# A change to a kernel

A Trainium2 kernel in raw Bass. Each change is traced through the code before it is run; then its result is given, and at the end why.

## The inputs

From the reference program:

~~~python
kernel_name = 'mk_adaln_ffn_d4_seqx_r4_4025f2'
~~~

The reference program's inputs, by name, type and shape:

~~~text
x: float32 [64, 64, 256]
fside_Bx1x1024x16_0: float32 [64, 1, 256, 16]
cond_1024: float32 [64, 256]
L0_cond_W: float32 [256, 256]
L0_cond_fc_bias: float32 [256]
L0_ffn_weight: float32 [256, 256]
L0_ffn_aux_weight1: float32 [256, 256]
L0_ffn_aux_weight2: float32 [256, 256]
L0_ffn_bias: float32 [256]
L1_cond_Wx: float32 [256, 1024]
L1_cond_Wh: float32 [256, 1024]
L1_cond_b: float32 [1024]
L1_ffn_W_r: float32 [256, 256]
L1_ffn_W_k: float32 [256, 256]
L1_ffn_W_v: float32 [256, 256]
L1_ffn_mu_r: float32 [256]
L1_ffn_mu_k: float32 [256]
L2_cond_Wx: float32 [256, 1024]
L2_cond_Wh: float32 [256, 1024]
L2_cond_b: float32 [1024]
L2_ffn_attn_mask: bool [1024, 1024]
L2_ffn_Wg: float32 [256, 16]
L2_ffn_Wq: float32 [16, 256, 64]
L2_ffn_bq: float32 [16, 64]
L2_ffn_Wkv: float32 [16, 256, 128]
L2_ffn_bkv: float32 [16, 128]
L2_ffn_Wo: float32 [16, 64, 256]
L2_ffn_bo: float32 [256]
L2_ffn_ln_g: float32 [256]
L2_ffn_ln_b: float32 [256]
L3_cond_W: float32 [256, 512]
L3_cond_b: float32 [256]
L3_cond_alpha: float32 [256]
L3_ffn_w_gate: float32 [1024, 256]
L3_ffn_w_up: float32 [1024, 256]
L3_ffn_w_down: float32 [256, 1024]
~~~

## The kernel

This version passes the check below. Parts that the changes do not touch are left out, as marked.

~~~python
from contextlib import ExitStack
import concourse.bass as bass
from concourse import mybir
F32 = mybir.dt.float32
F16 = mybir.dt.float16
BF16 = mybir.dt.bfloat16
U32 = mybir.dt.uint32
ACT = mybir.ActivationFunctionType
ALU = mybir.AluOpType
AX = mybir.AxisListType.X
P = 128
N = 64
T = 64
D = 256
KB = D // P
TOK = N * T
R = 16
GN = P // R
NG = N // GN
G4 = 4 * D
# ... lines 21 to 26 left out
NH = 16
# ... lines 28 to 32 left out
MAGIC = 12582912.0
HALF_AT = 1536.0
ROUND = MAGIC + 26112.0
EPS_LN = 1e-5
EPS_Q = 1e-5
NVEC = 34
NCON = 212
def build(nc, a, out):
    with ExitStack() as ctx:
# ... lines 42 to 50 left out
        area_x = sb("area_x", [P, 4 * CT * G4 * N // P])
        area_s = sb("area_s", [P, 7 * KB * D + 3584])
# ... lines 53 to 75 left out
        fwh, fwl = (half_words(area_w, 2 * WN + 3 * KB * D // 2 * j, 3 * KB * D // 2, 3, KB, D) for j in range(2))
        junk = area_w[:, 0:WN]
        wsm = view(area_s, 0, 7, KB, D)
        w0, wa, a1, a2 = (wsm[:, j] for j in range(4))
        work = view(area_s, 7 * KB * D, 3584)
# ... lines 81 to 83 left out
        p1t, mm0 = carve(0, KB, D), carve(512, KB, D)
# ... lines 85 to 87 left out
        lowu = view(area_x, KB * NG * P, NG, D)
        tnh = view(area_x, 4096, KB, 512)
        wabs = [view(area_x, 6144 + KB * D * j, KB, D) for j in range(2)]
# ... lines 91 to 105 left out
        zmask, ident, negiota = con[:, 0:GN], con[:, 8:136], con[:, 136:200]
# ... lines 107 to 135 left out
        bank = [ctx.enter_context(nc.psum_tensor(f"bank{j}", [P, 512], F32)) for j in range(8)]
        ld = {k: sem(f"loaded_{k}") for k in ("small", "wd", "w0", "w1", "wx0", "wx1", "wh0", "wh1")}
        ldg = [sem(f"loaded_group{g}") for g in range(NG)]
        S = {}
        def sg(name):
            if name not in S:
                S[name] = sem(name)
            return S[name]
# ... lines 144 to 151 left out
        PIECES = [(slice(0, D), 1), (slice(D, 2 * D), 0), (slice(2 * D, G4), 1)]
        def l0_pe(pe):
            def premultiply(dst, lhs, rhs):
                for j in range(KB):
                    for k in range(KB):
                        last = pe.matmul(dst[:, j * D:(j + 1) * D], lhs[:, k, j * P:(j + 1) * P], rhs[:, k, :],
# ... lines 158 to 218 left out
        def l0_dve(dve):
            dve.wait_ge(ld["small"], 64)
            for k in range(KB):
                dve.tensor_scalar(cb[:, k, :], cond[:, k, :], vec[:, FCB + k:FCB + k + 1], None, ALU.add)\
                   .then_inc(sg("init"), 1)
            dve.tensor_copy(identb[:], ident).then_inc(sg("init"), 1)
# ... lines 225 to 237 left out
            def add_row(g):
                for j in range(KB):
# ... lines 240 to 242 left out
                    dve.tensor_tensor(ypre[:, j, :].rearrange("p (t n) -> p t n", n=GN),
                                      bank[3 + 3 * j][:].rearrange("p (t n) -> p t n", n=GN),
                                      cb[:, j, g * GN:(g + 1) * GN].unsqueeze(1).to_broadcast([P, T, GN]),
                                      ALU.add).then_inc(sg("y_added"), 1)
            def residual(g):
                for j in range(KB):
                    dve.wait_ge(sg("f0_tanh"), 2 * g + j + 1)
                    dve.tensor_tensor(gcols(j, g), xin[:, g, j, :].rearrange("p (t n) -> p t n", n=GN),
                                      tnh[:, j, :].rearrange("p (t n) -> p t n", n=GN), ALU.add)\
# ... lines 252 to 289 left out
        def l0_act(act):
# ... lines 291 to 300 left out
            def f_sum(j):
                act.wait_ge(ld["w1"], 16)
                junk_free()
                out_ = junk[:, 0:KB * D] if j == 0 else flat3(wabs[j - 1])
                act.activation(out_, flat3(wsm[:, 4 + j]), ACT.Abs, accum_out=one(bd, FW + j)).then_inc(sg("abs"), 1)
            def w_sum(name, col):
                act.wait_ge(ld[name], 16)
                junk_free()
                act.activation(junk, flat3(rawv[name]), ACT.Abs, accum_out=one(bd, col)).then_inc(sg("abs"), 1)
# ... lines 310 to 357 left out
        def mix_bound(dve):
            dve.wait_ge(sg("abs"), 2)
            dve.tensor_tensor(bcol, muabs[:, 0:4], muabs[:, 4:8], ALU.add).then_inc(sg("bound"), 1)
            dve.wait_ge(sg("bound"), 1)
            dve.tensor_reduce(one(bd, MU), bcol, AX, ALU.max).then_inc(sg("bound"), 1)
        def key_bound(dve):
# ... lines 364 to 366 left out
            dve.tensor_reduce(one(bd, KQ), kbound, AX, ALU.max).then_inc(sg("bound"), 1)
            dve.tensor_tensor(kbsq, kbound, kbound, ALU.mult).then_inc(sg("bound"), 1)
        def sum_bounds(dve):
            dve.wait_ge(sg("bound_ps"), 2)
            dve.tensor_reduce(one(bd, VB), bank[7][:, 2:4], AX, ALU.max).then_inc(sg("bound"), 1)
            dve.wait_ge(sg("abs"), ABS_ALL)
            dve.tensor_reduce(one(bd, X1), xsum, AX, ALU.add).then_inc(sg("bound"), 1)
            dve.wait_ge(sg("bound"), 7)
            dve.tensor_scalar(one(bd, X1), one(bd, X1), 1.0, None, ALU.add).then_inc(sg("bound"), 1)
        def scales(dve):
# ... lines 377 to 383 left out
            done(dve.tensor_tensor(one(bd, X2), one(bd, X1), one(bd, VB), ALU.add), False)
# ... lines 385 to 387 left out
            done(dve.reciprocal(rc, pw))
# ... lines 389 to 397 left out
            done(dve.reciprocal(sc[:, 14:16], mh), False)
# ... lines 399 to 410 left out
            done(dve.tensor_reduce(mx[:, 4:5], vec[:, LNG:LNG + KB], AX, ALU.max, apply_absolute_value=True), False)
            done(dve.tensor_reduce(mx[:, 5:6], vec[:, LNB:LNB + KB], AX, ALU.max, apply_absolute_value=True))
            done(dve.scalar_tensor_tensor(mx[:, 6:7], mx[:, 4:5], D ** 0.5, mx[:, 5:6], ALU.mult, ALU.add))
            done(dve.scalar_tensor_tensor(mx[:, 3:4], one(pw, X2), 2.0, mx[:, 6:7], ALU.mult, ALU.add))
# ... lines 415 to 500 left out
        def wave_pe(pe):
# ... lines 502 to 550 left out
            def slot(q):
                st = stages(q)
                for s in range(CT):
# ... lines 554 to 564 left out
                    if st["F"] is not None and s in (0, 1):
                        f_part("kr"[s], st["F"])
# ... lines 567 to 646 left out
        def wave_dve(dve):
# ... lines 648 to 652 left out
            def cell(l, c, s):
# ... lines 654 to 656 left out
                dve.scalar_tensor_tensor(mi[l], g[:, 0:2, :], 1.0, g[:, 2:4, :], ALU.add, ALU.mult)\
                   .then_inc(sg(f"own{l}"), 1)
                dve.wait_ge(sg(f"tanhB{l}"), t + 1)
                dve.scalar_tensor_tensor(mf[l], g[:, 4:6, :], 1.0, cel[l][:], ALU.add, ALU.mult)\
                   .then_inc(sg(f"own{l}"), 1)
                dve.wait_ge(sg(f"own{l}"), 2 * t + 2)
                dve.scalar_tensor_tensor(cel[l][:], mf[l], 0.5, mi[l], ALU.mult, ALU.add)\
                   .then_inc(sg(f"cell{l}"), 1)
            def state(l, c, s):
# ... lines 666 to 670 left out
                dve.scalar_tensor_tensor(ht, g[:, 6:8, :].rearrange("p k (a n) -> p k a n", a=1), 1.0, as4(tc[l]),
                                         ALU.add, ALU.mult).then_inc(sg(f"state{l}"), 1)
# ... lines 673 to 684 left out
            def mix(name, c, k):
# ... lines 686 to 688 left out
                dve.scalar_tensor_tensor(xmix[j][:, k, :], dms[:, k, :], vec[:, m + k:m + k + 1],
                                         step_tokens(k, CT * c), ALU.mult, ALU.add).then_inc(sg("mixed"), 1)
# ... lines 691 to 699 left out
            def gate_v(c):
                dve.wait_ge(sg("f_done"), 3 * c + F_AT["v"])
                dve.wait_ge(sg("r_tanh"), c + 1)
                dve.scalar_tensor_tensor(flat3(vg), flat3(rg), 1.0, bank[2][:], ALU.add, ALU.mult)\
                   .then_inc(sg("v_gated"), 1)
            def residual(c):
                dve.wait_ge(sg("v_gated"), c + 1)
                dve.scalar_tensor_tensor(tokens(c), vg, s_v, tokens(c), ALU.mult, ALU.add).then_inc(sg("x2_done"), 1)
# ... lines 708 to 758 left out
        htok = h1[:].rearrange("p k t n -> p (k t n)")[:, 0:NT * D].rearrange("p (u d) -> p u d", d=D)
        wqkv = view(area_w, 0, NH, KB, 3 * DH)
        wo = area_h[:].bitcast(F32)[:, 0:NH // 2 * D].rearrange("p (m d) -> p m d", m=NH // 2)
# ... lines 762 to 780 left out
        aok = [view(area_q, 6144 + D * j, D) for j in range(4)]
# ... lines 782 to 795 left out
        def turned(pe, g):
# ... lines 797 to 801 left out
            for k in range(KB):
                for s in range(2):
                    mm = pe.transpose(o[:, k, :, s, :], htok[:, 2 * g + s, k * P:(k + 1) * P], ident)
            mm.then_inc(sg("yn_t"), 1)
        def back(dve, g):
            dve.wait_ge(sg("yn_t"), g + 1)
            for k in range(KB):
                o = res[:, k, CC * g:CC * (g + 1)]
                dve.scalar_tensor_tensor(o, bank[TURN_BANK[g]][:, k * CC:(k + 1) * CC], vec[:, LNG + k:LNG + k + 1], o,
                                         ALU.mult, ALU.add).then_inc(sg("x3_done"), 1)
# ... lines 812 to 848 left out
        def turn(pe, g):
# ... lines 850 to 856 left out
            for s in range(2):
                u = 2 * g + s
                for k in range(KB):
                    mm = pe.transpose(bank[g % 3][:, s * D + k * P:s * D + (k + 1) * P],
                                      h2[:, k, 2 * u:2 * u + 2, :], ident)
# ... lines 862 to 868 left out
        def l2_pe(pe):
            for g in range(EARLY_ROUTER, NT // 4):
                router(pe, g)
            for g in range(NT // 4):
                pe.wait_ge(sg("lg_copied"), g + 1)
                for i in range(4 * g, 4 * g + 4):
                    mm = pe.transpose(bank[3][:, i * NH:(i + 1) * NH], lgt[:, i * P:(i + 1) * P], ident[0:NH, 0:NH])
# ... lines 876 to 880 left out
            for q in range(NT // 2):
                pe.transpose(bank[4 + q // 4][:, (q % 4) * P:(q % 4 + 1) * P],
                             prep[:, 2 * q:2 * q + 2], ident).then_inc(sg("pt_done"), 1)
            for g in range(NT // 2):
# ... lines 885 to 890 left out
                for s in range(2):
                    mm = pe.transpose(bank[g % 2][:, s * P:(s + 1) * P], gtb[:, 2 * g + s], ident)
# ... lines 893 to 899 left out
            for m in range(NP_):
                for cc in range(2):
# ... lines 902 to 904 left out
                    for c in range(2):
                        for j in range(2):
                            h = 2 * m + j
                            col = (2 * cc + c) * NH + h
                            for k in range(KB):
                                mm = pe.matmul(bank[4 + n % 4][64 * j:64 * j + 64, c * 192:(c + 1) * 192],
                                               hgt[:, k, col:NT * P:64], wqkv[:, h, k, :],
# ... lines 912 to 914 left out
            pe.transpose(bank[0][:, 0:P], att, ident).then_inc(sg("att_t"), 1)
            pe.wait_ge(sg("pt_norm"), 2)
            pe.transpose(bank[1][:, 0:P], pt, ident).then_inc(sg("att_t"), 1)
            pe.wait_ge(sg("ld_wo"), 16)
            def turn_av(m):
# ... lines 920 to 922 left out
                for c in range(CAP):
                    for j in range(2):
                        mm = pe.matmul(bank[2 + m % 2][64 * j:64 * j + 64, c * N:(c + 1) * N], av[:, m, c, :],
                                       ident[:, 64 * j:64 * j + 64], start=True, stop=True)
# ... lines 927 to 940 left out
            for u in range(NT + 2):
                if u < NT:
                    if u >= 4:
                        pe.wait_ge(sg("aok"), u - 3)
                    for k in range(KB):
                        mm = pe.transpose(bank[4 + u % 4][:, k * P:(k + 1) * P], aot[:, k, u * P:(u + 1) * P], ident)
                    mm.then_inc(sg("ao_t"), 1)
                if u >= 2:
# ... lines 949 to 952 left out
                    pe.matmul(bank[v % 4][:, 0:D], gtb[:, v], aok[v % 4], start=True, stop=True)\
# ... lines 954 to 966 left out
        def l2_act(act):
# ... lines 968 to 1003 left out
            for u in range(NT):
# ... lines 1005 to 1007 left out
                act.copy(aok[u % 4], bank[4 + u % 4][:, 0:D]).then_inc(sg("aok"), 1)
# ... lines 1009 to 1029 left out
        def l2_dve(dve):
            b4 = bank[3][:].rearrange("p (i h) -> p i h", h=NH)
            dve.wait_ge(sg("lg_ps"), NT // 4 + 1)
            dve.tensor_reduce(lmax, b4, AX, ALU.max).then_inc(sg("dv"), 1)
# ... lines 1034 to 1037 left out
            dve.tensor_reduce(lsum, lgs, AX, ALU.add).then_inc(sg("dv"), 1)
            dve.wait_ge(sg("dv"), 2)
            dve.reciprocal(lrec, lsum).then_inc(sg("dv"), 1)
# ... lines 1041 to 1064 left out
            dve.tensor_reduce(sel, f8[:, :, 0:CAP], AX, ALU.add).then_inc(sg("dv"), 1)
            dve.wait_ge(sg("dv"), 5)
            for j in range(2):
                dve.tensor_scalar(sel2[:, :, j], sel, inhalf[:, j:j + 1], offhalf[:, j:j + 1], ALU.mult, ALU.add)\
# ... lines 1069 to 1081 left out
            for n in range(2 * NP_):
                m, cc = n // 2, n % 2
                dve.wait_ge(sg("qkv_ps"), n + 1)
                dve.tensor_tensor(qkv[:, m, 2 * cc:2 * cc + 2, :],
                                  bank[4 + n % 4][:, 0:384].rearrange("p (c x) -> p c x", c=2),
                                  bqkv[:, m].unsqueeze(1).to_broadcast([P, 2, 3 * DH]), ALU.add)\
# ... lines 1088 to 1092 left out
            dve.tensor_reduce(amax, bank[0][:, 0:P].rearrange("p (j t) -> p j t", j=2), AX, ALU.max)\
# ... lines 1094 to 1097 left out
            dve.reciprocal(arec, asum).then_inc(sg("dv"), 1)
# ... lines 1099 to 1105 left out
            for m in range(NP_):
# ... lines 1107 to 1110 left out
                dve.tensor_reduce(av[:, m], prod[m % 2].rearrange("p (i d j) -> p i d j", i=CAP, d=DH),
                                  AX, ALU.add).then_inc(sg("av"), 1)
            w3_split(dve)
            for u in range(NT):
# ... lines 1115 to 1119 left out
                dve.tensor_tensor(htok[:, u], bank[u % 4][:, 0:D], htok[:, u], ALU.add).then_inc(sg("y"), 1)
# ... lines 1121 to 1129 left out
            dve.tensor_scalar(rstd, mv[:, :, 1], EPS_LN, None, ALU.add).then_inc(sg("moments"), 1)
            dve.wait_ge(sg("act_out"), 4)
            dve.reciprocal(rstd, rstd).then_inc(sg("moments"), 1)
# ... lines 1133 to 1147 left out
        def scores(dve, m):
            dve.wait_ge(sg("prod"), m + 1)
            dve.tensor_reduce(att[:, 16 * m:16 * m + 16].rearrange("p (i j) -> p i j", i=CAP),
                              prod[m % 2].rearrange("p (i j d) -> p i j d", i=CAP, j=CAP), AX, ALU.add)\
# ... lines 1152 to 1174 left out
        h3 = [view(area_x, 256 * j, KB, 2, N) for j in range(2)]
# ... lines 1176 to 1182 left out
        xq = [view(area_x, 1152 + 256 * j, D) for j in range(2)]
        xqt = narrow(BF16, area_x, 1664, 128, KB, P)
        scal = view(area_x, 1792, 2, NT)
        kap, ko = scal[:, 0], scal[:, 1]
        gsc, usc = view(area_x, 1856, 2), view(area_x, 1858, 2)
        sg_ = [view(area_x, 2048 + 512 * j, 512) for j in range(2)]
        u2 = [view(area_x, 3072 + 1024 * j, INNER) for j in range(2)]
        aq = [view(area_x, 5120 + 1024 * j, INNER) for j in range(2)]
        aqt = [narrow(BF16, area_s, 4608 + 512 * j, 512, IB, P) for j in range(2)]
        ot = [view(area_s, 6144 + 256 * j, D) for j in range(2)]
        w3h, w3z = (g0[j][:].rearrange("p b n -> p (b n)").rearrange("p (k m) -> p k m", k=KB) for j in range(2))
        w3hi, w3lo = (narrow(F16, area_s, 6656 + 256 * j, 256, KB, D) for j in range(2))
# ... lines 1195 to 1204 left out
        wzhi, wzlo = (narrow(F16, area_s, 5632 + 256 * j, 256, KB, D) for j in range(2))
# ... lines 1206 to 1224 left out
        def w3_prepare(dve):
            dve.wait_ge(sg("ld_w3"), 32)
            for j, v in enumerate((w3h.rearrange("p k m -> p (k m)"), w3z.rearrange("p k m -> p (k m)"),
                                   vec[:, B3:B3 + KB])):
                dve.tensor_reduce(mx[:, j:j + 1], v, AX, ALU.max, apply_absolute_value=True).then_inc(sg("wpmax"), 1)
        def w3_split(dve):
# ... lines 1231 to 1240 left out
            done(dve.reciprocal(rtop, top))
# ... lines 1242 to 1245 left out
            done(dve.tensor_reduce(s_g3, lim, AX, ALU.min))
            done(dve.tensor_scalar(s_wh3, s_g3, 1.0 / HS, None, ALU.mult), False)
            done(dve.scalar_tensor_tensor(s_wz3, s_g3, 2.0 ** -13, top[:, 3:4], ALU.mult, ALU.mult), False)
            done(dve.reciprocal(ginv, s_g3))
# ... lines 1250 to 1259 left out
            dve.tensor_scalar(leak[:], vec[:, ALPHA:ALPHA + KB], -1.0, 1.0, ALU.mult, ALU.add).then_inc(sg("w3_own"), 1)
            dve.wait_ge(sg("w3_own"), W3_OWN)
            for k in range(KB):
                dve.tensor_scalar(leakt[:, k, :], cond[:, k, :], 0.0, leak[:, k:k + 1], ALU.mult, ALU.add)\
# ... lines 1264 to 1269 left out
        def quant_weights(dve):
            dve.wait_ge(sg("wsum_all"), 1)
            dve.tensor_scalar(winv, wsum, 1.0 / (D * INNER), EPS_Q, ALU.mult, ALU.max).then_inc(sg("wst"), 1)
            dve.wait_ge(sg("wst"), 1)
            dve.reciprocal(wscale, winv).then_inc(sg("wst"), 1)
            dve.tensor_scalar(winvo, winv[:, 2:3], 1.0 / 127.0, None, ALU.mult).then_inc(sg("wst"), 1)
            dve.memset(ceps, EPS_Q).then_inc(sg("wst"), 1)
# ... lines 1277 to 1286 left out
        def quant_store(act, j):
            act.wait_ge(sg("ao_ps"), KB * NP_)
            act.wait_ge(sg("wq_clip"), j + 1)
            act.activation(wq_[j], raw[j], ACT.Identity, bias=nmagic).then_inc(sg("wq"), 1)
        def l3_slots(eng, slot):
            for i in range(DEEP):
                slot(i)
            with eng.Fori(0, (NT - 2 - DEEP) // 2) as e:
                for p in range(2):
                    slot(2 * e + DEEP + p, p)
            for i in range(NT - 2, NT + DEEP):
                slot(i)
        def tiles(i):
            t = dict({n: i - v for n, v in LAG.items()}, S=i, Z=i + 1)
            return t if not isinstance(i, int) else {n: v if 0 <= v < NT else None for n, v in t.items()}
        def from_second(t):
            return not isinstance(t, int) or t >= 1
        def from_third(t):
            return not isinstance(t, int) or t >= 2
        def l3_pe(pe):
            sums = lambda b, s: bank[s][:, b * N:(b + 1) * N]
            def zw_product(t, s):
                if isinstance(t, int):
                    pe.wait_ge(sg("z_lo"), groups_upto(t))
                if from_third(t):
                    pe.wait_ge(sg("tg3"), t - 1)
                flat = lambda x: x.rearrange("p k n -> p (k n)")
                pe.matmul(bank[s][:, 0:KB * N], identb[:], flat(bias3[0]), start=True, stop=False)
                pe.matmul(bank[s][:, 0:KB * N], identb[:], flat(bias3[1]), start=False, stop=False)
                for w, half in ((wzhi, 0), (wzlo, 0), (wzhi, 1)):
                    for b in range(KB):
                        for k in range(KB):
                            pe.matmul(sums(b, s), w[:, k, b * P:(b + 1) * P], zsp[:, half, k, bass.ds(t * N, N)],
                                      start=False, stop=False)
            def step(t, s):
                if first(t):
                    for b in range(KB):
                        for k in range(KB):
                            mm = pe.matmul(sums(b, s), w3h[:, k, b * P:(b + 1) * P], cond[:, k, :],
                                           start=False, stop=(b == KB - 1 and k == KB - 1))
                    mm.then_inc(sg("g3"), 1)
                    return
                pe.wait_ge(sg("s3_lo"), 2 * t - 1)
                for w in (w3hi, w3lo):
                    for b in range(KB):
                        for k in range(KB):
                            pe.matmul(sums(b, s), w[:, k, b * P:(b + 1) * P], shi3[:, k, :], start=False, stop=False)
                pe.wait_ge(sg("s3_lo"), 2 * t)
                for b in range(KB):
                    for k in range(KB):
                        mm = pe.matmul(sums(b, s), w3hi[:, k, b * P:(b + 1) * P], slo3[:, k, :],
                                       start=False, stop=(b == KB - 1 and k == KB - 1))
                mm.then_inc(sg("g3"), 1)
            pe.wait_ge(sg("w3_own"), W3_OWN + KB)
            zw_product(0, 0)
            def gate_up(c, half):
                if first(c):
                    pe.wait_ge(sg("x3_done"), KB * (8 if half == 0 else 9))
                if from_second(c):
                    pe.wait_ge(sg("u2"), 2 * c + half - 1)
                for bk, w in ((4 + 2 * half, wgq), (5 + 2 * half, wuq)):
                    for k in range(KB):
                        mm = pe.matmul(bank[bk][:], xqt[:, k, :], w[:, k, half * 512:half * 512 + 512],
                                       start=(k == 0), stop=(k == KB - 1))
                mm.then_inc(sg("gu"), 1)
            def slot(i, par=None):
                par = i % 2 if par is None else par
                st = tiles(i)
                live = st["S"] is not None
                f, c, a_, d = st["F1"], st["F2"], st["A"], st["F3"]
                if live:
                    step(2 * i, 0)
                    zw_product(2 * i + 1, 1)
                for g in listed(TURN, i, 0):
                    turned(pe, g)
                if c is not None:
                    if live:
                        pe.wait_ge(sg("tg3"), 2 * i + 1)
                    pe.wait_ge(sg("xq"), c + 1)
                    for k in range(KB):
# ... lines 1367 to 1372 stand in the diff
                    pe.wait_ge(sg("aq"), 2 * a_ + 2)
                    if st["X4"] is not None:
                        pe.wait_ge(sg("x4"), st["X4"] + 1)
# ... lines 1376 to 1399 stand in the diff
                    pe.wait_ge(sg("aqt"), 2 * d + 2)
                    for b in range(IB):
                        mm = pe.matmul(bank[1][:, D:2 * D], aqt[par][:, b, :], wdq[:, b, :],
                                       start=(b == 0), stop=(b == IB - 1))
                    mm.then_inc(sg("f3_ps"), 1)
                if c is not None:
                    gate_up(c, 1)
                if d is not None:
                    pe.wait_ge(sg("ot"), d + 1)
                    if a_ is not None:
                        pe.wait_ge(sg("aqt"), 2 * a_ + 2)
                    else:
                        pe.wait_ge(sg("x4"), st["X4"] + 1)
                    for k in range(KB):
                        mm = pe.transpose(bank[3][:, k * P:(k + 1) * P], ot[par][:, k * P:(k + 1) * P], ident)
                    mm.then_inc(sg("f4_t"), 1)
            l3_slots(pe, slot)
        def l3_act(act):
            act.preload_act_table(ACT.Silu)
            act.wait_ge(sg("w3_own"), W3_OWN)
            def gate(t, s):
                act.wait_ge(sg("g3"), t + 1)
                act.activation(tg3.rearrange("p k n -> p (k n)"), bank[s][:, 0:KB * N], ACT.Tanh, scale=ginv)\
                   .then_inc(sg("tg3"), 1)
            def state(t, par, s):
                act.wait_ge(sg("pre4"), 2 * t + 2)
                act.activation(h3[par][:, :, s, :], pre4, ACT.Tanh).then_inc(sg("h3"), 1)
            def silu(c, par, half):
                act.wait_ge(sg("gu"), 2 * c + half + 1)
                if from_second(c):
                    act.wait_ge(sg("u2"), 2 * c + half - 1)
                act.activation(sg_[half], bank[4 + 2 * half][:], ACT.Silu, scale=gsc[:, par:par + 1])\
                   .then_inc(sg("silu"), 1)
            def aqt_copy(c, par, half):
                act.wait_ge(sg("f3_t"), c + 1)
                h = slice(half * IB // 2, (half + 1) * IB // 2)
                act.activation(aqt[par][:, h, :].rearrange("p k m -> p (k m)"),
                               bankh[3][:, half * 512:half * 512 + 512], ACT.Identity, bias=nround)\
                   .then_inc(sg("aqt"), 1)
            def scaled(q, par, half):
                act.wait_ge(sg("qs"), q + 1)
                if half == 0 and from_third(q):
                    act.wait_ge(sg("f3_t"), q - 1)
                h = slice(half * 512, half * 512 + 512)
                act.activation(aq[par][:, h], u2[par][:, h], ACT.Identity, bias=pround, scale=usc[:, par:par + 1])\
                   .then_inc(sg("aq"), 1)
            def down_scaled(i, par, c):
                act.wait_ge(sg("f3_ps"), c + 1)
                act.wait_ge(sg("ko"), c + 1)
                if from_third(c):
                    act.wait_ge(sg("f4_t"), c - 1)
                act.activation(ot[par], bank[1][:, D:2 * D], ACT.Identity, scale=ko[:, bass.ds(c, 1)])\
                   .then_inc(sg("ot"), 1)
            def slot(i, par=None):
                par = i % 2 if par is None else par
                st = tiles(i)
                live = st["S"] is not None
                c, u, q, a_ = st["F2"], st["U"], st["Q"], st["A"]
                if live:
                    gate(2 * i, 0)
                splits = listed(SPLIT, i, 0)
                for g in splits[:1]:
                    z_high(act, g)
                if u is not None:
                    silu(u, 1 - par, 1)
                if c is not None:
                    act.wait_ge(sg("f2_t"), c + 1)
                    act.activation(xqt.rearrange("p k m -> p (k m)"), bankh[0][:, 2 * P:4 * P], ACT.Identity,
                                   bias=nround).then_inc(sg("xqt"), 1)
                if live:
                    state(2 * i, par, 0)
                for g in splits[1:]:
                    z_high(act, g)
                for g in listed(NORM, i, 0):
# ... lines 1474 to 1487 stand in the diff
                    z_high(act, g)
                for g in listed(NORM, i, 1):
# ... lines 1490 to 1497 stand in the diff
        def l3_dve(dve):
            def mix_gate(t):
                if isinstance(t, int):
                    dve.wait_ge(sg("x3_done"), KB * groups_upto(t))
                dve.wait_ge(sg("tg3"), t + 1)
                dve.scalar_tensor_tensor(gz, tg3, 1.0, res[:, :, bass.ds(t * N, N)], ALU.add, ALU.mult)\
                   .then_inc(sg("pre4"), 1)
            def mix_leak(t):
                dve.wait_ge(sg("pre4"), 2 * t + 1)
                dve.wait_ge(sg("hl"), t + 1)
                dve.scalar_tensor_tensor(pre4, gz, 0.5, hl, ALU.mult, ALU.add).then_inc(sg("pre4"), 1)
            def split(t, par, s):
                dve.wait_ge(sg("h3"), t + 1)
                dve.tensor_scalar(shi3, h3[par][:, :, s, :], HS, None, ALU.mult).then_inc(sg("s3_lo"), 1)
                dve.wait_ge(sg("s3_lo"), 2 * t + 1)
                dve.scalar_tensor_tensor(slo3, h3[par][:, :, s, :], HS, shi3, ALU.mult, ALU.subtract)\
                   .then_inc(sg("s3_lo"), 1)
            col = lambda x, i: x[:, bass.ds(i, 1)]
            kmax, ks, kr = (kx_[:, j:j + 1] for j in range(3))
            qmax, qv, qr = (qa[:, j:j + 1] for j in range(3))
            def largest(u, par):
                dve.wait_ge(sg("u2"), 2 * u + 2)
                dve.tensor_reduce(qmax, u2[par], AX, ALU.max, apply_absolute_value=True).then_inc(sg("q_own"), 1)
            def gated(c, par, half):
                dve.wait_ge(sg("silu"), 2 * c + half + 1)
                if half == 0 and from_third(c):
                    dve.wait_ge(sg("aq"), 2 * c - 2)
                dve.tensor_tensor(u2[par][:, half * 512:half * 512 + 512], sg_[half], bank[5 + 2 * half][:],
                                  ALU.mult).then_inc(sg("u2"), 1)
            def slot(i, par=None):
                par = i % 2 if par is None else par
# ... lines 1529 to 1550 stand in the diff
                    back(dve, g)
# ... lines 1552 to 1591 stand in the diff
            pool.partition_all_reduce(mx[:, 0:4], mx[:, 0:4], P, bass.bass_isa.ReduceOp.max).then_inc(sg("wmax"), 1)
            pool.wait_ge(sg("init"), 7)
            pool.wait_ge(sg("wsum"), 3)
            pool.partition_all_reduce(wsum, wsum, P, bass.bass_isa.ReduceOp.add).then_inc(sg("wsum_all"), 1)
            pool.wait_ge(sg("w3_own"), W3_OWN + KB)
            pool.wait_ge(sg("ao_t"), NT)
            pool.tensor_tensor(hl, cond[:], leakt[:], ALU.mult).then_inc(sg("hl"), 1)
            def keep(t, par, s):
                pool.wait_ge(sg("s3_lo"), 2 * t + 2)
                pool.tensor_tensor(hl, h3[par][:, :, s, :], leakt[:], ALU.mult).then_inc(sg("hl"), 1)
            def slot(i, par=None):
                par = i % 2 if par is None else par
                st = tiles(i)
                for s in range(2):
                    if st["S"] is not None:
                        keep(2 * i + s, par, s)
            l3_slots(pool, slot)
        @block.sync
        def _(sp):
            for tile, name in ((vec, "vec"), (con, "con"), (cond, "cond"), (wg, "wg")):
                sp.dma_start(tile[:], a[name]).then_inc(ld["small"], 16)
            def group(g):
                sp.dma_start(xin[:, g], a["xt"][:, g]).then_inc(ldg[g], 16)
                sp.dma_start(area_x[:, 0:4096].rearrange("p (v y) -> p v y", v=2)[:, :, g * D:(g + 1) * D],
                             a["low"][:, g]).then_inc(ldg[g], 16)
            def raw_weight(name):
                sp.dma_start(rawv[name], a[name]).then_inc(ld[name], 16)
            group(0)
            sp.dma_start(wsm[:, 0:1], a["wsm"][:, 0:1]).then_inc(ld["wd"], 16)
            sp.dma_start(wsm[:, 1:4], a["wsm"][:, 1:4]).then_inc(ld["w0"], 16)
            group(1)
            group(2)
            sp.dma_start(wsm[:, 4:7], a["wsm"][:, 4:7]).then_inc(ld["w1"], 16)
            group(3)
            raw_weight("wh0")
            raw_weight("wx0")
            group(4)
            raw_weight("wh1")
            raw_weight("wx1")
            for g in range(5, NG):
                group(g)
            l3_loads(sp)
            l2_loads(sp)
            l3_raw_loads(sp)
            l3_store(sp)
        @block.gpsimd
        def _(pool):
            pool.wait_ge(sg("bound"), 8)
            pool.wait_ge(sg("abs"), ABS_ALL)
            pool.partition_all_reduce(bd[:, 0:NB], bd[:, 0:NB], P, bass.bass_isa.ReduceOp.max)\
                .then_inc(sg("bounds_all"), 1)
            l2_pool(pool)
            l3_pool(pool)
        @block.tensor
        def _(pe):
            l0_pe(pe)
            wave_pe(pe)
            l2_pe(pe)
            l3_pe(pe)
        @block.scalar
        def _(act):
            l0_act(act)
            wave_act(act)
            l2_act(act)
            l3_act(act)
        @block.vector
        def _(dve):
            l0_dve(dve)
            wave_dve(dve)
            l2_dve(dve)
            l3_dve(dve)
def blocks(np, w):
    return np.ascontiguousarray(w.reshape(-1, P, w.shape[1]).transpose(1, 0, 2))
def constants(np):
    p = np.arange(P)[:, None]
    half = (p // 64 == np.arange(2)[None]).astype(np.float32)
    return np.concatenate([
        (p // R == np.arange(GN)[None]).astype(np.float32) / (D * R),
        np.eye(P, dtype=np.float32),
        np.broadcast_to(-np.arange(N, dtype=np.float32), (P, N)),
        (p // NH % CAP == np.arange(CAP)[None]).astype(np.float32),
        half, 5.0 * (1.0 - half),
        np.tile(np.float32([MAGIC, -MAGIC, ROUND, -HALF_AT]), (P, 1))], 1).astype(np.float32)
def lay_out(i):
    import numpy as np
    i = {k: np.asarray(v) for k, v in i.items()}
    gates = np.r_[0:D, 3 * D:4 * D, D:3 * D]
    fs = i["fside_Bx1x1024x16_0"][:, 0]
    cols = lambda v: v.reshape(-1, P).T
    a = {
# ... lines 1682 to 1686 left out
        "low": np.ascontiguousarray(np.stack([
            fs.transpose(1, 0, 2).reshape(KB, P, NG, P).transpose(1, 2, 0, 3).reshape(P, NG, D),
            blocks(np, fs.transpose(0, 2, 1).reshape(N * R, D))], 2)),
# ... lines 1690 to 1703 left out
    a["wo"] = np.ascontiguousarray(i["L2_ffn_Wo"].reshape(NH // 2, P, D).transpose(1, 0, 2))
    w3 = i["L3_cond_W"]
    a["w3"] = np.ascontiguousarray(np.stack([blocks(np, w3[:, :D].T), blocks(np, w3[:, D:].T)], 1))
# ... lines 1707 to 1709 left out
def kernel(**inputs):
# ... lines 1711 to 1718 left out
    return r.results[0]["out_xt"].reshape(P, KB, T, N).transpose(3, 2, 1, 0).reshape(N, T, D)
~~~

## The check

Each version is built for the chip and then run in the instruction-level simulator with its race detector on. The run must end, and the outputs must be finite and agree with the reference within bounds. A version can fail by a data race, a semaphore race, a deadlock, NaN or inf, wrong values, a read of memory that it has not written, or a refusal by the build. The simulator fills memory that was never written with NaN and refuses most reads of bytes that still belong to an earlier tile. The race detector takes semaphore waits and drains, with what follows from them, as order. Queue order serves between TensorE's matmuls and transposes, except in the row-tile case below; on another engine it does not order a compute instruction's write after an earlier compute instruction's read, whatever the distance. It also counts as data races, when nothing orders them, two engines on one PSUM bank and 32-partition quadrant, reads included; two matmuls from different row tiles of one tiling mode into one bank and quadrant; and two Pool instructions in which different Q7 cores both read or both write the same 16 partitions, the cores being counted from each operand's start partition. A wait on an engine's compute instruction covers its earlier compute instructions. Most reads of SBUF or PSUM bytes last written under another tensor's name are refused, padding included.

## Change 1, to the kernel above

~~~diff
--- before.py
+++ after.py
@@ -1367,6 +1367,13 @@
                         mm = pe.transpose(bankh[0][:, 2 * P + k * P:2 * P + (k + 1) * P],
                                           low_half(xq[par][:, k * P:(k + 1) * P]), identb[:])
                     mm.then_inc(sg("f2_t"), 1)
+                if f is not None:
+                    if c is not None:
+                        pe.wait_ge(sg("xq"), c + 1)
+                    pe.wait_ge(sg("h3"), 2 * f + 2)
+                    for k in range(KB):
+                        mm = pe.transpose(bank[2][:, k * P:(k + 1) * P], h3[1 - par][:, k], ident)
+                    mm.then_inc(sg("f1_t"), 1)
                 if a_ is not None:
                     if first(a_):
                         pe.wait_ge(sg("x3_done"), KB * (NT // 2))
@@ -1376,24 +1383,17 @@
                     for b in range(IB):
                         mm = pe.transpose(bankh[3][:, b * P:(b + 1) * P], low_half(aq[1 - par][:, b * P:(b + 1) * P]), identb[:])
                     mm.then_inc(sg("f3_t"), 1)
-                if f is not None:
-                    if c is not None:
-                        pe.wait_ge(sg("xq"), c + 1)
-                    pe.wait_ge(sg("h3"), 2 * f + 2)
-                    for k in range(KB):
-                        mm = pe.transpose(bank[2][:, k * P:(k + 1) * P], h3[1 - par][:, k], ident)
-                    mm.then_inc(sg("f1_t"), 1)
+                if c is not None:
+                    pe.wait_ge(sg("xqt"), c + 1)
+                    gate_up(c, 0)
+                if live:
+                    step(2 * i + 1, 1)
                 if st["Z"] is not None:
                     if c is not None:
                         pe.wait_ge(sg("xqt"), c + 1)
                     zw_product(2 * i + 2, 0)
-                if live:
-                    step(2 * i + 1, 1)
                 for g in listed(TURN, i, 1):
                     turned(pe, g)
-                if c is not None:
-                    pe.wait_ge(sg("xqt"), c + 1)
-                    gate_up(c, 0)
                 if d is not None:
                     if live:
                         pe.wait_ge(sg("tg3"), 2 * i + 2)
@@ -1474,14 +1474,17 @@
                     normed(act, g)
                 if a_ is not None:
                     aqt_copy(a_, 1 - par, 0)
-                    aqt_copy(a_, 1 - par, 1)
+                if q is not None:
+                    scaled(q, par, 0)
                 if live:
                     gate(2 * i + 1, 1)
                 splits = listed(SPLIT, i, 1)
                 for g in splits[:1]:
                     z_high(act, g)
                 if q is not None:
-                    scaled(q, par, 0)
+                    scaled(q, par, 1)
+                if a_ is not None:
+                    aqt_copy(a_, 1 - par, 1)
                 if live:
                     state(2 * i + 1, par, 1)
                 for g in splits[1:]:
@@ -1490,8 +1493,6 @@
                     normed(act, g)
                 if st["F3"] is not None:
                     down_scaled(i, par, st["F3"])
-                if q is not None:
-                    scaled(q, par, 1)
                 if c is not None:
                     silu(c, par, 0)
             l3_slots(act, slot)
@@ -1529,22 +1530,35 @@
                 st = tiles(i)
                 live = st["S"] is not None
                 c, q, f, u = st["X4"], st["Q"], st["F1"], st["U"]
-                if q is not None:
-                    dve.wait_ge(sg("q_own"), 3 * q + 1)
-                    dve.tensor_scalar(qv, qmax, col(kap, q), EPS_Q, ALU.mult, ALU.max).then_inc(sg("q_own"), 1)
                 if c is not None:
                     dve.wait_ge(sg("f4_t"), c + 1)
                     r_ = res[:, :, bass.ds(c * P, P)]
                     dve.tensor_tensor(r_, bank[3][:, 0:D].rearrange("p (k x) -> p k x", k=KB), r_, ALU.add)\
                        .then_inc(sg("x4"), 1)
+                if u is not None:
+                    gated(u, 1 - par, 0)
+                if q is not None:
+                    dve.wait_ge(sg("q_own"), 3 * q + 1)
+                    dve.tensor_scalar(qv, qmax, col(kap, q), EPS_Q, ALU.mult, ALU.max).then_inc(sg("q_own"), 1)
+                if live:
+                    mix_gate(2 * i)
+                    mix_leak(2 * i)
                 if q is not None:
                     dve.wait_ge(sg("q_own"), 3 * q + 2)
                     dve.reciprocal(qr, qv).then_inc(sg("q_own"), 1)
-                if live:
-                    mix_gate(2 * i)
-                    mix_leak(2 * i)
-                if u is not None:
-                    gated(u, 1 - par, 0)
+                if f is not None:
+                    dve.wait_ge(sg("f1_t"), f + 1)
+                    dve.tensor_reduce(kmax, bank[2][:, 0:D], AX, ALU.max, apply_absolute_value=True)\
+                       .then_inc(sg("f1_own"), 1)
+                    dve.wait_ge(sg("f1_own"), 3 * f + 1)
+                    dve.tensor_scalar(ks, kmax, EPS_Q, 1.0 / 127.0, ALU.max, ALU.mult).then_inc(sg("f1_own"), 1)
+                if q is not None:
+                    dve.wait_ge(sg("q_own"), 3 * q + 3)
+                    dve.tensor_scalar(usc[:, par:par + 1], qr, col(kap, q), 127.0, ALU.mult, ALU.mult)\
+                       .then_inc(sg("qs"), 1)
+                if f is not None:
+                    dve.wait_ge(sg("f1_own"), 3 * f + 2)
+                    dve.reciprocal(kr, ks).then_inc(sg("f1_own"), 1)
                 if live:
                     split(2 * i, par, 0)
                 for g in listed(TURN, i, 0):
@@ -1552,40 +1566,26 @@
                 for g in listed(SPLIT, i, 0):
                     z_low(dve, g)
                 if f is not None:
-                    dve.wait_ge(sg("f1_t"), f + 1)
-                    dve.tensor_reduce(kmax, bank[2][:, 0:D], AX, ALU.max, apply_absolute_value=True)\
-                       .then_inc(sg("f1_own"), 1)
-                if q is not None:
-                    dve.wait_ge(sg("q_own"), 3 * q + 3)
-                    dve.tensor_scalar(usc[:, par:par + 1], qr, col(kap, q), 127.0, ALU.mult, ALU.mult)\
-                       .then_inc(sg("qs"), 1)
-                if f is not None:
-                    dve.wait_ge(sg("f1_own"), 3 * f + 1)
-                    dve.tensor_scalar(ks, kmax, EPS_Q, 1.0 / 127.0, ALU.max, ALU.mult).then_inc(sg("f1_own"), 1)
-                if u is not None:
-                    gated(u, 1 - par, 1)
-                if f is not None:
                     dve.wait_ge(sg("f1_own"), 3 * f + 2)
                     dve.tensor_scalar(gsc[:, 1 - par:2 - par], winv[:, 0:1], ks, None, ALU.mult)
                     dve.tensor_scalar(col(kap, f), winv[:, 1:2], ks, None, ALU.mult)
-                    dve.wait_ge(sg("f1_own"), 3 * f + 2)
-                    dve.reciprocal(kr, ks).then_inc(sg("f1_own"), 1)
+                    dve.wait_ge(sg("f1_own"), 3 * f + 3)
+                    dve.tensor_scalar(xq[1 - par], bank[2][:, 0:D], kr, ROUND, ALU.mult, ALU.add).then_inc(sg("xq"), 1)
+                if u is not None:
+                    gated(u, 1 - par, 1)
                 if live:
                     mix_gate(2 * i + 1)
                     mix_leak(2 * i + 1)
-                if f is not None:
-                    dve.wait_ge(sg("f1_own"), 3 * f + 3)
-                    dve.tensor_scalar(xq[1 - par], bank[2][:, 0:D], kr, ROUND, ALU.mult, ALU.add).then_inc(sg("xq"), 1)
                 if q is not None:
                     dve.tensor_scalar(col(ko, q), qv, winvo, None, ALU.mult).then_inc(sg("ko"), 1)
+                if u is not None:
+                    largest(u, 1 - par)
                 if live:
                     split(2 * i + 1, par, 1)
                 for g in listed(TURN, i, 1):
                     back(dve, g)
                 for g in listed(SPLIT, i, 1):
                     z_low(dve, g)
-                if u is not None:
-                    largest(u, 1 - par)
             l3_slots(dve, slot)
         def l3_pool(pool):
             pool.wait_ge(sg("wpmax"), 3)
~~~

### Trace

1. Hunks in order.
 - PE, first two hunks: the F1 transposes (bank 2, `f1_t`) move ahead of the A transposes (bank 3). `gate_up(c, 0)` (banks 4, 5) and `step(2 * i + 1, 1)` (bank 1) move ahead of `zw_product(2 * i + 2, 0)` (bank 0) and of the second `turned`.
 - ACT: `scaled(q, par, 0)` moves before `gate(2 * i + 1, 1)`, `aqt_copy(a_, 1 - par, 1)` to after it, and `scaled(q, par, 1)` up to between those two (`aq`, `aqt`).
 - DVE: the x4 add and `gated(u, ., 0)` come first. The F1 reduce, `ks`, `usc` and `kr` move before `split(2 * i)`. `gsc`, `kap` and `xq` now precede `gated(u, ., 1)`, and `largest` precedes the second split.

2. Lags. The `LAG` line is left out. F1 reads `h3[1 - par]` and writes `xq[1 - par]`, and F2 reads `xq[par]`. With two buffers, tile i of S gives F1=i-1 and F2=i-2. `silu(u, 1 - par, 1)` has odd lag and follows F2, so U=i-3; a lag of 5 would read a replaced `gsc` column. In the same way Q=i-4, A=i-5, F3=i-6, X4=i-7.

3. PE banks. Is bank 0 safe with `zw_product(2 * i + 2, 0)` later? It keeps `xqt >= c + 1` and, from `from_third`, `tg3 >= 2 * i + 1`, so both ACT reads of bank 0 are done. Bank 1: the down product waits `tg3 >= 2 * i + 2`, and the next slot's bank 1 write follows PE's `ot >= d + 1`. Bank 2: the F1 transposes wait `xq >= c + 1`, which is DVE's last read. Bank 3: `x4` stands before the A transposes, and `aqt >= 2 * a_ + 2` before F4. These close. The F2 transposes clear bank 0's bits (the Trainium skill's PSUM page says a 2-byte transpose does so), but `step(2 * i, 0)` has been read and the next group has not begun.

4. Does a middle slot, i=10, deadlock? PE reaches `gate_up(8, 0)` needing `u2 >= 15`, which is `gated(7, ., 0)`. That now stands early on DVE and waits `silu >= 15` from ACT's slot 9. `step(21, 1)` needs `s3_lo >= 42` from `split(20)`; DVE reaches that after `f1_t >= 10`, which PE posts earlier, and `h3 >= 21` comes from ACT before `aqt_copy`. `scaled(6, 0)` needs `qs >= 7`, issued before that split. `gate(21, 1)` then has `g3`. No cycle.

5. First trip of `gate_up(0, 0)`, i=2: `x3_done >= 16` now stands before `turned` for (2,1). The contents of `TURN` are left out, so whether group 7 is turned by then cannot be closed.

6. DVE scratch. `usc` overwrites a column read by `scaled(q-2)`. `gated(u, ., 0)` waits `aq >= 2u-2 = 2q`, covering it; in the last Q slot the previous slot's gate covers it. `kr` keeps its `3 * f + 2` wait and `xq` its `3 * f + 3` wait. `largest` still waits `u2 >= 2 * u + 2`. Counts agree.

7. `gsc`. The write is `dve.tensor_scalar(gsc[:, 1 - par:2 - par], winv[:, 0:1], ks, ...)`. The reader is `silu(u, 1 - par, 1)` with `scale=gsc[:, par:par + 1]`, where the helper's `par` is the caller's `1 - par`: the same column, in the same slot. What puts the write after that read? Formerly `gated(u, 1 - par, 1)` came first, with `dve.wait_ge(sg("silu"), 2 * c + half + 1)`. That wait now follows the write.

8. A substitute for live slots: `split(2 * i, par, 0)` waits `h3 >= 2i+1`, posted by `state(2 * i, par, 0)`, which ACT issues after `silu(u, ., 1)`. A wait on ACT's instruction covers its earlier ones, so slots up to NT-1 are ordered.

9. The drain. NT = 64*64/128 = 32. `l3_slots` runs slots up to NT + DEEP - 1, and at i=32 `st["S"]` is None, so there is no split, gate or state. Yet f=31 and u=29. With par=0, DVE writes `gsc[:, 1:2]`, and ACT's `silu(29, 1, 1)` reads `gsc[:, 1:2]`.
 DVE's waits before the write: `f4_t >= 26`; `silu >= 59`, which is half 0 from ACT's slot 31; `aq >= 56`; `q_own`; `f1_t >= 32`; `f1_own`. For `f1_t`, PE waited on `xq >= 31`, `h3 >= 64` (state 63, ACT slot 31) and, earlier, `ot` and `aqt` of slot 31. None reaches ACT's slot 32, where `silu(29, 1, 1)` is issued. `silu >= 60` is taken only later, in `gated(29, 1, 1)`. Nothing orders the read and the write.

10. Weighing. The `gsc` pair is unordered whatever the timing, so the detector reports it. A deadlock through unseen `TURN` entries is only possible. Forecast: a data race between ScalarE's read and VectorE's write of `gsc` in slot 32.

Verdict before the run: it fails with a data race (chance of passing: 8 in 100).

### Result

The version failed with a data race.

~~~text
RaceCondition: Single-core race (core 0)
WRITE(area_x) without proper synchronization with prior op READ(area_x) which is Activation instruction #1228, but this WRITE is only synchronized with Activation instructions through #1227.
Prior Instruction I-8402 : ACT Activation wait:S[u2]>=58 out=[dt.float32@area_x_set+2560:[[8192, 128], [1, 512]]] in=[dt.float32@bank6_set:[[512, 128], [1, 512]], 0, dt.float32@area_x_set+1857:[[8192, 128], [1, 1]], 0] func=ActivationFunctionType.Silu  update:S[silu]++1
Current Instruction I-10772 : DVE TensorScalarPtr wait:S[f1_own]>=95 out=[dt.float32@area_x_set+1857:[[8192, 128], [1, 1]]] in=[dt.float32@wst_set+3:[[15, 128], [1, 1]], dt.float32@small_set+1:[[12, 128], [1, 1]]] op0=AluOpType.mult reverse0=False op1=AluOpType.bypass reverse1=False apply_transpose=False is_tensor_scalar_addr=False is_scalar_tensor_tensor=False is_tensor_tensor_scan=False negate_second_output=False 
~~~

## Trying a fix

Steps 7 and 9 found this. ScalarE #1228 waits `u2>=58`, so it is `silu(29, 1, 1)` reading `area_x+1857`, the column `gsc[:, 1:2]`. The DVE write waits `f1_own>=95`, which is 3 * 31 + 2, hence slot 32. Its `silu >= 60` wait must precede that write.

~~~diff
--- before.py
+++ after.py
@@ -1568,4 +1568,6 @@
                 if f is not None:
                     dve.wait_ge(sg("f1_own"), 3 * f + 2)
+                    if u is not None:
+                        dve.wait_ge(sg("silu"), 2 * u + 2)
                     dve.tensor_scalar(gsc[:, 1 - par:2 - par], winv[:, 0:1], ks, None, ALU.mult)
                     dve.tensor_scalar(col(kap, f), winv[:, 1:2], ks, None, ALU.mult)
~~~

The new wait counts both `silu` halves of tile u, the last readers of the `gsc` column, in every slot. Its increment needs only `gu` and `u2` counts that the previous slot supplies, and ScalarE issues it before anything that needs this slot's `xq`, so no cycle is expected. No count changes. The reported write lies in slot 32, so the first trip of `gate_up(0, 0)` apparently passed. A hidden race in the later drain remains the main risk. Chance of passing: 88 in 100.

The patched version passed the check.

The run confirms that the `silu` wait closes the reported race, and it ended, so no deadlock showed; the patched version was not run on a chip. The patch cures the fault. In live slots from 3 on, the `h3` wait of `split(2 * i, par, 0)` already covers that read, as step 8 found, so the new wait adds order only in slot 32. There it also holds back `kap` and `xq`, which do not need it; the wait and the `gsc` write could likely stand below `xq`. "in every slot" is false: `if u is not None` skips slots 1 and 2, where no earlier tile has used the column. "needs only" omits `g3`, awaited by the earlier `gate(2 * i, 0)`.

## Why change 1 failed

Before the change, `gated(u, 1 - par, 1)` stood ahead of the `gsc` write, and its `silu` wait put ScalarE's read before that write.

Rule: queue order on one engine does not by itself order another engine's instructions. A write over bytes that another engine read earlier needs order from waits or drains, directly or through other engines (the check's text). The Trainium skill's architecture page calls unsynchronised access to the same memory a real hazard, so a chip could scale tile 29 by tile 31's factor (not run).

The trace in hindsight. Step 9 decided it, with step 7 naming the lost wait and step 8 limiting the hole to the drain; all three hold.

Step 1 is loose in one detail: `step(2 * i + 1, 1)` already stood ahead of the second `turned`, so only `gate_up(c, 0)` moved past it.

Step 2 inferred the lags because the `LAG` line is left out; the message bears out that reader and writer are two tiles apart. Step 5 left open whether `TURN` lets `x3_done >= 16` be met before the second `turned` of slot 2. The patched version keeps that PE order and ends its run, so this doubt is closed for the simulator. The bank, deadlock and scratch checks of steps 3, 4 and 6 concern order that the patched version shares, and its run reported no fault there.

To carry over. When a write to reused memory moves ahead of an instruction whose wait covered another engine's read, look for other order, direct or through other engines, in every slot where both the read and the write run, above all in drain slots where the live-only waits are skipped.
